# A change to a kernel

A Trainium2 kernel in Tile. Each change is traced through the code before it is run; then its result is given, and at the end why.

## The inputs

From the reference program:

~~~python
kernel_name = 'mk_adaln_ffn_d1_seqx_r4_f74301'
_drawn_inputs = setup_inputs
def setup_inputs(seed: int=0):
    np.random.seed(seed)
    _w = jnp.asarray
    def _rec_inputs():
        import jax
        import jax.numpy as jnp
        _rk = jax.random.key(seed)
        x = -1.394e-06 + 0.9999 * jax.random.normal(jax.random.fold_in(_rk, 1), (16, 256, 512), jnp.float32)
        _lenS = 256 - jax.random.randint(jax.random.fold_in(_rk, 7), (16,), 0, max(1, 256 // 4) + 1, jnp.int32)
        _lenS2 = 256 - jax.random.randint(jax.random.fold_in(_rk, 8), (16,), 0, max(1, 256 // 4) + 1, jnp.int32)
        cond_2048 = -0.00499425 + 1.0058 * jax.random.normal(jax.random.fold_in(_rk, 11), (16, 512), jnp.float32)
        return (x, cond_2048)
    x, cond_2048 = _rec_inputs()
    def _L0_cond_setup():
        import jax, jax.numpy as jnp
        import numpy as np
        B, T, D = (16, 128, 512)
        key = jax.random.key(seed)
        k0, k1, k2, k3 = jax.random.split(key, 4)
        scale = 1.0 / np.sqrt(D)
        return {'initial_state': jax.random.normal(k0, (B, D), jnp.float32), 'inputs': jax.random.normal(k1, (B, T, D), jnp.float32), 'W_ih': jax.random.normal(k2, (D, 3 * D), jnp.float32) * scale, 'W_hh': jax.random.normal(k3, (D, 3 * D), jnp.float32) * scale, 'b_ih': jnp.zeros((3 * D,), jnp.float32), 'b_hh': jnp.zeros((3 * D,), jnp.float32)}
    _L0_cond_all = _L0_cond_setup()
    _L0_cond_in = {k: v for k, v in _L0_cond_all.items() if k in ('W_ih', 'W_hh', 'b_ih', 'b_hh')}
    del _L0_cond_all
    def _L0_ffn_setup():
        import jax, jax.numpy as jnp
        import numpy as np
        IN_F, OUT_F = (512, 512)
        N_EXPERTS, RANK, TOP_K = (8, 128, 2)
        key = jax.random.key(seed)
        k_x, k_r, k_a, k_b = jax.random.split(key, 4)
        hidden_states = jax.random.normal(k_x, (4, 1024, IN_F), dtype=jnp.float32)
        router_w = jax.random.normal(k_r, (IN_F, N_EXPERTS), dtype=jnp.float32) * IN_F ** (-0.5)
        Wa = jax.random.normal(k_a, (N_EXPERTS, IN_F, RANK), dtype=jnp.float32) * IN_F ** (-0.5)
        Wb = jax.random.normal(k_b, (N_EXPERTS, RANK, OUT_F), dtype=jnp.float32) * RANK ** (-0.5)
        return {'hidden_states': hidden_states, 'router_w': router_w, 'Wa': Wa, 'Wb': Wb}
    _L0_ffn_all = _L0_ffn_setup()
    _L0_ffn_in = {k: v for k, v in _L0_ffn_all.items() if k in ('router_w', 'Wa', 'Wb')}
    del _L0_ffn_all
    return {'x': x, 'cond_2048': cond_2048, 'L0_cond_W_ih': _L0_cond_in['W_ih'], 'L0_cond_W_hh': _L0_cond_in['W_hh'], 'L0_cond_b_ih': _L0_cond_in['b_ih'], 'L0_cond_b_hh': _L0_cond_in['b_hh'], 'L0_ffn_router_w': _L0_ffn_in['router_w'], 'L0_ffn_Wa': _L0_ffn_in['Wa'], 'L0_ffn_Wb': _L0_ffn_in['Wb']}
def setup_inputs(seed=0):
    import zlib
    import numpy as np
    out = dict(_drawn_inputs(seed))
    spreads = {'L0_cond_b_ih': (0.0, 0.1), 'L0_cond_b_hh': (0.0, 0.1)}
    factors = {}
    for name, (base, spread) in spreads.items():
        noise = np.random.default_rng([zlib.crc32(name.encode()), seed]).standard_normal(out[name].shape)
        drawn = base * np.exp(spread * noise) if base else spread * noise
        out[name] = jnp.asarray(drawn.astype(out[name].dtype))
    for name, factor in factors.items():
        out[name] = (out[name] * factor).astype(out[name].dtype)
    return out
~~~

## The kernel

This version passes the check below.

~~~python
from contextlib import ExitStack
import concourse.bass as bass
import concourse.tile as tile
from concourse import mybir
from concourse.masks import make_identity, make_upper_triangular
from concourse._compat import with_exitstack
FP = mybir.dt.float32
I32 = mybir.dt.int32
ORDER = mybir.DependencyInfo(
    mybir.DependencyClass.NoSync, mybir.DependencyReason.DATA
)
SYNC = mybir.DependencyInfo(
    mybir.DependencyClass.Sync, mybir.DependencyReason.DATA
)
AF = mybir.ActivationFunctionType
ALU = mybir.AluOpType
AX = mybir.AxisListType
PSUM = bass.MemoryType.PSUM
P = 128
TS = 8
CHUNKS = [7, 11, 7, 4]
U = 64
LAG = 10
EARLY = list(range(82, 128, 4))
ROOM = {
    "ps": 3, "xg": 4, "wa": 3, "wb": 3, "xt": 2, "at": 2, "yg": 2, "xr": 3, "a": 1, "aT": 1,
    "hc": 1, "load": 2, "copy": 2, "turn": 2, "early": 2,
}
def keep_order(tc):
    last = {}
    for ins in list(tc.nc.cur_bb.bb.instructions):
        if ins.engine in last:
            tc.add_manual_dep(ins, last[ins.engine], ORDER, reason="order")
        last[ins.engine] = ins.name
@with_exitstack
def gru_moe_kernel(
    ctx: ExitStack,
    tc: tile.TileContext,
    x: bass.AP,
    cond: bass.AP,
    w_ih: bass.AP,
    w_hh: bass.AP,
    b_ih: bass.AP,
    b_hh: bass.AP,
    router_w: bass.AP,
    wa: bass.AP,
    wb: bass.AP,
    out: bass.AP,
):
    nc = tc.nc
    pe, dve, act, pool, sp = nc.tensor, nc.vector, nc.scalar, nc.gpsimd, nc.sync
    B, T, D = x.shape
    E, _, R = wa.shape
    NJ = D // P
    NQ = P // 32
    NB = T // TS
    NM = TS // 2
    G = 3 * D
    HE = E // 2
    NU = P // U
    def n_units(k):
        return (2 * P * k + (U - 1) * E) // U
    def slabs_of(k):
        return (n_units(k) + NU - 1) // NU
    const = ctx.enter_context(tc.tile_pool(name="const", bufs=1))
    xp = ctx.enter_context(tc.tile_pool(name="xp", bufs=2))
    xtp = ctx.enter_context(tc.tile_pool(name="xtp", bufs=3))
    stp = ctx.enter_context(tc.tile_pool(name="stp", bufs=3))
    rwp = ctx.enter_context(tc.tile_pool(name="rwp", bufs=2))
    chk = ctx.enter_context(tc.tile_pool(name="chk", bufs=2))
    slb = ctx.enter_context(tc.tile_pool(name="slb", bufs=4))
    dram = ctx.enter_context(
        tc.tile_pool(name="dram", bufs=2, space=bass.MemoryType.DRAM)
    )
    dramc = ctx.enter_context(
        tc.tile_pool(name="dramc", bufs=1, space=bass.MemoryType.DRAM)
    )
    moe = ctx.enter_context(tc.tile_pool(name="moe", bufs=2))
    ps_g = ctx.enter_context(tc.tile_pool(name="ps_g", bufs=1, space=PSUM))
    ps_b = ctx.enter_context(tc.tile_pool(name="ps_b", bufs=3, space=PSUM))
    ps_r = ctx.enter_context(tc.tile_pool(name="ps_r", bufs=1, space=PSUM))
    def big(name):
        return ps_b.tile([P, 512], FP, tag="big", name=name)
    xs = {}
    def load_x(i):
        xt = xp.tile([P, NM, P], FP, tag="x", name=f"x_{i}")
        for j in range(NJ):
            for s in range(2):
                p0 = 32 * j + 16 * s
                sp.dma_start(
                    xt[p0 : p0 + B],
                    x[:, i * TS + s : (i + 1) * TS : 2, j * P : (j + 1) * P],
                )
        xs[i] = xt
    load_x(0)
    h0 = const.tile([P, P], FP, name="h0")
    dve.memset(h0, 0.0)
    for j in range(NJ):
        act.dma_start(
            h0[32 * j + 16 : 32 * j + 32, :], cond[:, j * P : (j + 1) * P]
        )
    b_rows = {}
    for side, src in enumerate((b_ih, b_hh)):
        for g in (0, 2, 1):
            tag = ("xg", "wbg")[side]
            b_rows[side, g] = slb.tile(
                [1, D], FP, tag=tag, bufs=(4, 3)[side], name=f"b_{side}_{g}"
            )
            act.dma_start(b_rows[side, g], src[None, g * D : (g + 1) * D])
    def load_w(name, src):
        w = const.tile([P, NQ, G], FP, name=name)
        for q in range(NQ):
            for j in range(NJ):
                d0 = j * P + q * 32
                sp.dma_start(w[32 * j : 32 * j + 32, q, :], src[d0 : d0 + 32, :])
        return w
    wih = load_w("wih", w_ih)
    whh = load_w("whh", w_hh)
    load_x(1)
    wr_sb = const.tile([P, NQ, E], FP, name="wr_sb")
    wa_sb = const.tile([P, NQ, E, R], FP, name="wa_sb")
    wb_sb = const.tile([P, E, D], FP, name="wb_sb")
    zero = const.tile([P, 512], FP, name="zero")
    pool.memset(zero, 0.0)
    ones = const.tile([P, 1], FP, name="ones")
    pool.memset(ones, 1.0)
    half = const.tile([P, 1], FP, name="half")
    pool.memset(half, 0.5)
    ident = const.tile([P, P], FP, name="ident")
    make_identity(nc, ident)
    upper = const.tile([P, P], FP, name="upper")
    make_upper_triangular(nc, upper, val=1.0, diag=False)
    ones_sq = const.tile([P, P], FP, name="ones_sq")
    pool.memset(ones_sq, 1.0)
    KM = max(CHUNKS)
    SM = max(slabs_of(k) for k in CHUNKS)
    UM = NU * SM
    pages = const.tile([P, NU * KM], FP, name="pages")
    for k in range(NU * KM):
        pool.memset(pages[:, k : k + 1], float(U * k))
    count = const.tile([P, UM], FP, name="count")
    for k in range(UM):
        pool.memset(count[:, k : k + 1], float(k))
    before = const.tile([P, E, E], FP, name="before")
    pool.memset(before, 0.0)
    for e in range(1, E):
        pool.memset(before[:, e, 0:e], 1.0)
    x_slots = [
        dramc.tile([SM * P, D], FP, name=f"x_slots_{n}") for n in range(2)
    ]
    x_users = [[], []]
    n_slots = [max(slabs_of(k) for k in CHUNKS[n::2]) for n in range(2)]
    def clear(n, k):
        ins = sp.dma_start(x_slots[n][k * P : (k + 1) * P, :], zero).ins
        x_users[n].append(ins.name)
    hists = []
    for n in range(3):
        hist = const.tile([P, TS, NQ, 48], FP, name=f"hist_{n}")
        pool.memset(hist, 0.0)
        hists.append(hist)
    rt = ps_r.tile([P, 512], FP, name="rt")
    pe.matmul(rt, lhsT=zero[:, 0:P], rhs=zero, start=True, stop=True)
    banks = []
    for n in range(2):
        pair = []
        for what in ("rn", "z"):
            g = ps_g.tile([P, 512], FP, name=f"{what}_{n}")
            for j in range(NJ):
                pe.matmul(
                    g[32 * j : 32 * j + 32, :], lhsT=zero[:, 0:32], rhs=zero,
                    start=True, stop=True,
                )
            pair.append(g)
        banks.append(pair)
    bias = const.tile([P, 4, P], FP, name="bias")
    bias_ps = big("bias_ps")
    for n, parts in enumerate((((0, 0), (1, 0)), ((1, 2),), ((0, 2),), ((0, 1), (1, 1)))):
        for k, (side, g) in enumerate(parts):
            for j in range(NJ):
                pe.matmul(
                    bias_ps[32 * j : 32 * j + 32, n * P : (n + 1) * P],
                    lhsT=ones_sq[0:1, 0:32],
                    rhs=b_rows[side, g][:, j * P : (j + 1) * P],
                    start=(k == 0), stop=(k == len(parts) - 1),
                )
    act.copy(bias.rearrange("p g d -> p (g d)"), bias_ps)
    xts = {}
    early = {}
    seeds = []
    def seed(m):
        if m < T // 2:
            src = early.pop(m) if m in EARLY else bias
            for n, b in enumerate((src[:, 0:3, :], src[:, 3:4, :])):
                b = b.rearrange("p g d -> p (g d)")
                ins = act.copy(banks[m % 2][n][:, 0 : b.shape[1]], b).ins
                if seeds:
                    tc.add_manual_dep(ins, seeds[-1].name, SYNC, reason="seen")
                seeds.append(ins)
    def trans_x(m):
        if m < T // 2 and m not in EARLY:
            xt = xtp.tile([P, NQ, 32], FP, tag="xT", name=f"xT_{m}")
            dve.transpose(
                xt.rearrange("p q c -> p (q c)"), xs[m // NM][:, m % NM, :]
            )
            xts[m] = xt
    def gate_in(m, q, seen=None):
        if m in EARLY:
            return
        w = wih[:, q, :].rearrange("p (g j d) -> p g j d", g=3, j=NJ)
        rn, zb = banks[m % 2]
        for j in range(NJ):
            pe.matmul(
                rn[32 * j : 32 * j + 32, 0 : 3 * P].rearrange(
                    "p (g d) -> p g d", g=3
                )[:, 0:3:2, :],
                lhsT=xts[m][:, q, :], rhs=w[:, 0:3:2, j, :],
                start=False, stop=(q == NQ - 1), skip_group_check=True,
            )
        for j in range(NJ):
            ins = pe.matmul(
                zb[32 * j : 32 * j + 32, 0:P],
                lhsT=xts[m][:, q, :], rhs=w[:, 1, j, :],
                start=False, stop=(q == NQ - 1), skip_group_check=True,
            ).ins
            if seen is not None and j == 0:
                tc.add_manual_dep(ins, seen.name, SYNC, reason="seen")
    def softmax(i, lg, nrm):
        rn = moe.tile([P, 1], FP, tag="rn", name=f"rn_{i}")
        dve.tensor_scalar_max(rn, nrm, 2e-12)
        dve.reciprocal(rn, rn)
        ls = moe.tile([P, E], FP, tag="ls", name=f"ls_{i}")
        dve.tensor_scalar_mul(ls, lg[:, 0:E], rn)
        mx = moe.tile([P, 1], FP, tag="mx", name=f"mx_{i}")
        dve.reduce_max(mx, ls, axis=AX.X)
        dve.tensor_scalar_mul(mx, mx, -1.0)
        ex = moe.tile([P, E], FP, tag="ex", name=f"ex_{i}")
        sm = moe.tile([P, 1], FP, tag="sm", name=f"sm_{i}")
        act.activation(ex, ls, AF.Exp, bias=mx, accum_out=sm)
        return ex, sm
    def top2(i, ex, sm, mask, cb):
        pr = moe.tile([P, 14], FP, tag="pr", name=f"pr_{i}")
        pool.memset(pr[:, E:14], 2.0)
        rs = moe.tile([P, 1], FP, tag="rs", name=f"rs_{i}")
        dve.reciprocal(rs, sm)
        dve.tensor_scalar_mul(pr[:, 0:E], ex, rs)
        m8 = moe.tile([P, 8], FP, tag="m8", name=f"m8_{i}")
        dve.max(m8, pr)
        rp = moe.tile([P, 14], FP, tag="rp", name=f"rp_{i}")
        dve.match_replace(rp, m8, pr, -1.0)
        s2 = moe.tile([P, 1], FP, tag="s2", name=f"s2_{i}")
        dve.tensor_scalar(s2, m8[:, 6:7], m8[:, 7:8], 2.0, ALU.add, ALU.mult)
        dve.reciprocal(s2, s2)
        dve.tensor_scalar(mask, rp[:, 0:E], 0.0, None, ALU.is_lt)
        dve.scalar_tensor_tensor(cb, pr[:, 0:E], s2, mask, ALU.mult, ALU.mult)
    class Piece:
        def __init__(self, gap=1, cost=0.0, pe=(), then=(), takes="", gives=""):
            self.gap, self.cost = gap, cost
            self.pe, self.then = list(pe), list(then)
            self.takes, self.gives = takes.split(), gives.split()
    def tokens(h, q, c):
        b0 = 16 + 4 * c
        return h[:, :, q, b0 : b0 + 4].rearrange("p t b -> p b t")
    def router(h):
        for q in range(NQ):
            for c in range(NJ):
                pe.matmul(
                    rt[32 * c : 32 * c + E, 0:32].rearrange("p (b t) -> p b t", t=TS),
                    lhsT=wr_sb[:, q, :], rhs=tokens(h, q, c),
                    start=(q == 0), stop=(q == NQ - 1),
                )
    class Early:
        def __init__(self, m):
            self.m, self.x = m, None
        def load(self):
            m = self.m
            if self.x is not None:
                return
            self.x = slb.tile([P, D], FP, tag="yg1", bufs=2, name=f"xe_{m}")
            for j in range(NJ):
                for s in range(2):
                    p0 = 32 * j + 16 * s
                    sp.dma_start(
                        self.x[p0 : p0 + B, 0:P],
                        x[:, 2 * m + s, j * P : (j + 1) * P],
                    )
        def turn(self):
            self.xt = slb.tile([P, NQ, 32], FP, tag="at", bufs=2, name=f"xTe_{self.m}")
            dve.transpose(self.xt.rearrange("p q c -> p (q c)"), self.x[:, 0:P])
        def into(self, what, q):
            if what == "rn" and q == 0:
                self.ps = big(f"gi_{self.m}").rearrange("p (g d) -> p g d", g=4)
            w = wih[:, q, :].rearrange("p (g j d) -> p g j d", g=3, j=NJ)
            for j in range(NJ):
                g = self.ps[32 * j : 32 * j + 32]
                if what == "rn":
                    pe.matmul(
                        g[:, 0:3:2, :], lhsT=self.xt[:, q, :], rhs=w[:, 0:3:2, j, :],
                        start=(q == 0), stop=(q == NQ - 1),
                    )
                else:
                    pe.matmul(
                        g[:, 3, :], lhsT=self.xt[:, q, :], rhs=w[:, 1, j, :],
                        start=(q == 0), stop=(q == NQ - 1),
                    )
        def keep(self):
            gi = slb.tile([P, 4, P], FP, tag="yg0", bufs=2, name=f"ge_{self.m}")
            act.copy(gi[:, 0, :], self.ps[:, 0, :])
            act.copy(gi[:, 2:4, :], self.ps[:, 2:4, :])
            pool.tensor_copy(gi[:, 1, :], bias[:, 1, :])
            pool.tensor_add(gi[:, 0, :], gi[:, 0, :], bias[:, 0, :])
            pool.tensor_add(gi[:, 2:4, :], gi[:, 2:4, :], bias[:, 2:4, :])
            self.gi = gi
        def store(self):
            self.dram = dramc.tile([P, 4, P], FP, name=f"gd_{self.m}")
            sp.dma_start(self.dram, self.gi)
            at_step(2 * self.m - 16, self.back)
        def back(self):
            early[self.m] = moe.tile([P, 4, P], FP, tag="gl", name=f"gl_{self.m}")
            sp.dma_start(early[self.m], self.dram)
        def plan(self):
            pieces = [
                Piece(then=[("load",)], takes="early"),
                Piece(gap=2, then=[("turn",)], takes="at"),
            ] + [
                Piece(gap=0, cost=c, pe=[("into", what, q)])
                for what, c in (("rn", 0.43), ("z", 0.22))
                for q in range(NQ)
            ] + [Piece(then=[("store",)], gives="early")]
            pieces[2].gap, pieces[2].takes = 1, ["ps"]
            pieces[9].then, pieces[9].gives = [("keep",)], ["ps", "at"]
            return pieces
    earlies = [Early(m) for m in EARLY]
    for a in earlies[0:2]:
        a.load()
    for j in range(NJ):
        sp.dma_start(
            wr_sb[32 * j : 32 * j + 32, :, :],
            router_w[j * P : (j + 1) * P, :].rearrange("(q c) e -> c q e", c=32),
        )
        for q in range(NQ):
            d0 = j * P + q * 32
            sp.dma_start(
                wa_sb[32 * j : 32 * j + 32, q, :, :],
                wa[:, d0 : d0 + 32, :].rearrange("e c r -> c e r"),
            )
    sp.dma_start(wb_sb, wb.rearrange("e r f -> r e f"))
    class Chunk:
        def __init__(self, c, k):
            self.c, self.k = c, k
            self.n_slabs = slabs_of(k)
            self.mask = chk.tile([P, KM + 1, E], FP, tag="mask", name=f"mask_{c}")
            self.pre = chk.tile([P, KM + 1, E], FP, tag="pre", name=f"pre_{c}")
            self.cb = chk.tile([P, KM, E], FP, tag="cb", name=f"cb_{c}")
            pool.memset(self.pre[:, 0, :], 0.0)
            pool.memset(self.mask[:, k, :], 0.0)
            self.x = x_slots[c % 2]
            self.y = dramc.tile([self.n_slabs * P, D], FP, name=f"y_slots_{c}")
            self.rows = []
            self.scatters, self.loads = [], []
        def ranks(self):
            c, k = self.c, self.k
            ps = rt
            n = k * E
            pe.matmul(
                ps[:, 0 : n + E], lhsT=ones_sq,
                rhs=self.pre[:, 0 : k + 1, :].rearrange("p k e -> p (k e)"),
                start=True, stop=False,
            )
            pe.matmul(
                ps[:, 0 : n + E], lhsT=upper,
                rhs=self.mask[:, 0 : k + 1, :].rearrange("p k e -> p (k e)"),
                start=False, stop=True,
            )
            self.rank = chk.tile([P, KM + 1, E], FP, tag="rank", name=f"rk_{c}")
            dve.tensor_copy(
                self.rank[:, 0 : k + 1, :].rearrange("p k e -> p (k e)"),
                ps[:, 0 : n + E],
            )
        def places(self):
            c, k = self.c, self.k
            n = NU * k
            full = chk.tile([P, E, NU * KM], FP, tag="full", bufs=1, name=f"full_{c}")
            dve.tensor_tensor(
                full[:, :, 0:n],
                self.rank[:, k, :, None].broadcast_to([P, E, n]),
                pages[:, None, 0:n].broadcast_to([P, E, n]),
                ALU.is_gt,
            )
            t8 = chk.tile([P, E], FP, tag="t8", name=f"t8_{c}")
            dve.reduce_sum(t8, full[:, :, 0:n], axis=AX.X)
            self.t8 = t8
        def places2(self):
            c, k, t8 = self.c, self.k, self.t8
            tri = chk.tile([P, E, E], FP, tag="tri", name=f"tri_{c}")
            dve.tensor_tensor(
                tri, before, t8[:, None, :].broadcast_to([P, E, E]), ALU.mult
            )
            first = chk.tile([P, E], FP, tag="first", name=f"first_{c}")
            dve.reduce_sum(first, tri, axis=AX.X)
            slot = chk.tile([P, KM, E], FP, tag="slot", name=f"slot_{c}")
            sv = slot[:, 0:k, :]
            dve.scalar_tensor_tensor(
                sv, first[:, None, :].broadcast_to([P, k, E]), float(U),
                self.rank[:, 0:k, :], ALU.mult, ALU.add,
            )
            dve.scalar_tensor_tensor(
                sv, sv, 1.0, self.mask[:, 0:k, :], ALU.add, ALU.mult
            )
            self.first, self.sv = first, sv
        def places3(self):
            c, k, sv = self.c, self.k, self.sv
            self.hi = chk.tile([P, KM], FP, tag="hi", name=f"hi_{c}")
            dve.reduce_max(self.hi[:, 0:k], sv, axis=AX.X)
            lo = chk.tile([P, KM], FP, tag="lo", name=f"lo_{c}")
            dve.reduce_sum(lo[:, 0:k], sv, axis=AX.X)
            dve.tensor_sub(lo[:, 0:k], lo[:, 0:k], self.hi[:, 0:k])
            self.idx = []
            for v, what in ((self.hi, "ihi"), (lo, "ilo")):
                ix = chk.tile([P, KM], I32, tag=what, bufs=3, name=f"{what}_{c}")
                dve.tensor_scalar(
                    ix[:, 0:k], v[:, 0:k], -1.0, 0.0, ALU.add, ALU.max
                )
                self.idx.append(ix)
        def experts(self):
            c, S = self.c, NU * self.n_slabs
            end = chk.tile([P, E], FP, tag="end", name=f"end_{c}")
            dve.tensor_add(end, self.first, self.t8)
            past = chk.tile([P, UM, E - 1], FP, tag="past", bufs=1, name=f"past_{c}")
            dve.tensor_tensor(
                past[:, 0:S, :],
                end[:, None, 0 : E - 1].broadcast_to([P, S, E - 1]),
                count[:, 0:S, None].broadcast_to([P, S, E - 1]),
                ALU.is_le,
            )
            ef = chk.tile([P, UM], FP, tag="ef", name=f"ef_{c}")
            dve.reduce_sum(ef[:, 0:S], past[:, 0:S, :], axis=AX.X)
            self.expert = chk.tile([P, UM], I32, tag="expert", name=f"expert_{c}")
            dve.tensor_copy(self.expert[:, 0:S], ef[:, 0:S])
        def weights(self):
            c, k = self.c, self.k
            eq = chk.tile([P, KM, E], FP, tag="eq", name=f"eq_{c}")
            dve.tensor_tensor(
                eq[:, 0:k, :], self.sv,
                self.hi[:, 0:k, None].broadcast_to([P, k, E]), ALU.is_equal,
            )
            dve.tensor_mul(eq[:, 0:k, :], eq[:, 0:k, :], self.cb[:, 0:k, :])
            whi = chk.tile([P, KM], FP, tag="whi", bufs=3, name=f"whi_{c}")
            dve.reduce_sum(whi[:, 0:k], eq[:, 0:k, :], axis=AX.X)
            wlo = chk.tile([P, KM], FP, tag="wlo", bufs=3, name=f"wlo_{c}")
            dve.reduce_sum(wlo[:, 0:k], self.cb[:, 0:k, :], axis=AX.X)
            dve.tensor_sub(wlo[:, 0:k], wlo[:, 0:k], whi[:, 0:k])
            self.w = [whi, wlo]
        def fetch(self, k):
            ht = moe.tile([P, D], FP, tag="ht2", bufs=2, name=f"ht2_{self.c}_{k}")
            sp.dma_start(ht, self.rows[k].rearrange("b t d -> (b t) d"))
            self.ht = getattr(self, "ht", {})
            self.ht[k] = ht
        def scatter(self, k):
            for ix in self.idx:
                ins = pool.indirect_dma_start(
                    out=self.x[:, :],
                    out_offset=bass.IndirectOffsetOnAxis(ap=ix[:, k : k + 1], axis=0),
                    in_=self.ht[k][:, :],
                    in_offset=None,
                    bounds_check=SM * P - 1,
                    oob_is_err=False,
                ).ins
                key = f"scatter_{self.c}"
                if self.scatters:
                    tc.declare_no_dep(ins, group=key, reason="different slots")
                tc.add_to_no_dep_group(key, ins)
                for name in x_users[self.c % 2]:
                    tc.add_manual_dep(ins, name, SYNC, reason="slots")
                self.scatters.append(ins.name)
        def plan(self):
            k = self.k
            pieces = [
                Piece(gap=7, cost=0.9, pe=[("ranks",)],
                      then=[("places",), ("places2",)]),
                Piece(then=[("places3",)]),
                Piece(then=[("experts",)]),
                Piece(then=[("weights",)]),
            ] + [Piece() for _ in range(k - 2)]
            pieces[0].then[:0] = [("fetch", m) for m in range(2)]
            for m in range(k):
                pieces[2 + m].then.append(("scatter", m))
                if m + 2 < k:
                    pieces[2 + m].then.append(("fetch", m + 2))
            return pieces
    class Route:
        def __init__(self, i, hist, rows, chunk, k):
            self.i, self.hist, self.rows = i, hist, rows
            self.chunk, self.k = chunk, k
        def keep(self):
            hd = dram.tile([B, TS, D], FP, tag="H", bufs=14, name=f"H_{self.i}")
            for j in range(NJ):
                for s in range(2):
                    p0 = 32 * j + 16 * s
                    sp.dma_start(
                        hd[:, s:TS:2, j * P : (j + 1) * P],
                        self.rows[p0 : p0 + B, s:TS:2, :],
                    )
            self.chunk.rows.append(hd)
        def fetch(self):
            self.ht = moe.tile([P, D], FP, tag="ht", name=f"ht_{self.i}")
            sp.dma_start(
                self.ht, self.chunk.rows[self.k].rearrange("b t d -> (b t) d")
            )
        def logits(self):
            router(self.hist)
        def soft0(self):
            self.lg = moe.tile([P, 32], FP, tag="lgs", name=f"lg_{self.i}")
            dve.transpose(self.lg, rt[:, 0:32])
        def norm(self):
            i = self.i
            ss = moe.tile([P, 1], FP, tag="ss", name=f"ss_{i}")
            act.activation(self.ht, self.ht, AF.Square, accum_out=ss)
            self.nrm = moe.tile([P, 1], FP, tag="nrm", name=f"nrm_{i}")
            pool.tensor_tensor(self.nrm, ss, half, ALU.pow)
        def soft1(self):
            self.ex, self.sm = softmax(self.i, self.lg, self.nrm)
        def soft2(self):
            ch, k = self.chunk, self.k
            top2(self.i, self.ex, self.sm, ch.mask[:, k, :], ch.cb[:, k, :])
            pool.tensor_add(ch.pre[:, k + 1, :], ch.pre[:, k, :], ch.mask[:, k, :])
        def plan(self):
            return [
                Piece(then=[("keep",)]),
                Piece(cost=0.35, pe=[("logits",)], then=[("fetch",), ("soft0",)]),
                Piece(gap=2, then=[("norm",)]),
                Piece(then=[("soft1",)]),
                Piece(then=[("soft2",)]),
            ]
    class Slab:
        def __init__(self, chunk, n):
            self.chunk, self.n = chunk, n
            self.name = f"{chunk.c}_{n}"
        def load(self):
            n, ch = self.n, self.chunk
            self.xg = slb.tile([P, P // 32, P], FP, tag="xg", name=f"xg_{self.name}")
            for j in range(NJ):
                ins = sp.dma_start(
                    self.xg[32 * j : 32 * j + 32],
                    ch.x[n * P : (n + 1) * P, j * P : (j + 1) * P].rearrange(
                        "(g s) d -> s g d", s=32
                    ),
                ).ins
                for name in ch.scatters:
                    tc.add_manual_dep(ins, name, SYNC, reason="slots")
                ch.loads.append(ins.name)
            if n == ch.n_slabs - 1:
                x_users[ch.c % 2] = ch.loads
        def expert(self, u):
            k = NU * self.n + u
            return pool.value_load(
                self.chunk.expert[0:1, k : k + 1], min_val=0, max_val=E - 1
            )
        def weights_a(self):
            self.wa = slb.tile(
                [P, NU, NQ, R], FP, tag="wag", bufs=3, name=f"wag_{self.name}"
            )
            for u in range(NU):
                e = self.expert(u)
                pool.tensor_copy(
                    self.wa[:, u, :, :],
                    wa_sb[:, :, bass.ds(e, 1), :].rearrange("p q e r -> p (q e) r"),
                )
        def weights_b(self):
            self.wb = slb.tile([P, NU, D], FP, tag="wbg", bufs=3, name=f"wbg_{self.name}")
            for u in range(NU):
                e = self.expert(u)
                pool.tensor_copy(
                    self.wb[:, u, :],
                    wb_sb[:, bass.ds(e, 1), :].rearrange("p e f -> p (e f)"),
                )
        def turn(self):
            self.xt = slb.tile([P, NQ, P], FP, tag="xgT", bufs=2, name=f"xgT_{self.name}")
            dve.transpose(
                self.xt.rearrange("p q (g s) -> p g q s", s=32),
                self.xg.rearrange("p g (q c) -> p g q c", c=32),
            )
        def down(self, u):
            if u == 0:
                self.ps = big(f"at_ps_{self.name}")
            us = slice(U * u, U * u + U)
            for q in range(NQ):
                for c in range(NJ):
                    c32 = slice(32 * c, 32 * c + 32)
                    pe.matmul(
                        self.ps[c32, us], lhsT=self.wa[:, u, q, c32],
                        rhs=self.xt[:, q, us], start=(q == 0), stop=(q == NQ - 1),
                    )
        def mid(self):
            self.at = slb.tile([P, P], FP, tag="at", bufs=2, name=f"at_{self.name}")
            act.copy(self.at, self.ps[:, 0:P])
        def up(self, n):
            if n == 0:
                self.ps = big(f"y_ps_{self.name}")
            half = slice(n * (D // 2), (n + 1) * (D // 2))
            for c in range(NJ):
                c32 = slice(32 * c, 32 * c + 32)
                pe.matmul(
                    self.ps[c32, half], lhsT=self.at[:, c32],
                    rhs=self.wb[:, 32 * c // U, half],
                    start=True, stop=True,
                )
        def store(self):
            n = self.n
            y = slb.tile([P, D], FP, tag="y", bufs=2, name=f"y_{self.name}")
            act.copy(y, self.ps)
            sp.dma_start(self.chunk.y[n * P : (n + 1) * P, :], y)
        def plan(self):
            return [
                Piece(then=[("load",)], takes="xg load", gives="load"),
                Piece(gap=2, then=[("weights_a",)], takes="wa copy", gives="copy"),
                Piece(then=[("weights_b",)], takes="wb copy", gives="copy"),
                Piece(then=[("turn",)], takes="xt turn", gives="xg turn"),
                Piece(cost=0.45, pe=[("down", 0)], takes="ps"),
                Piece(gap=0, cost=0.45, pe=[("down", 1)], then=[("mid",)],
                      takes="at", gives="ps xt wa"),
                Piece(cost=0.43, pe=[("up", 0)], takes="ps"),
                Piece(gap=0, cost=0.43, pe=[("up", 1)], then=[("store",)],
                      gives="ps wb at"),
            ]
    class Combine:
        def __init__(self, i, chunk, k):
            self.i, self.chunk, self.k = i, chunk, k
        def load(self):
            i, ch = self.i, self.chunk
            self.xr = moe.tile([P, D], FP, tag="xr", bufs=3, name=f"xr_{i}")
            sp.dma_start(self.xr, x[:, i * TS : (i + 1) * TS, :])
            self.y = []
            for n, ix in enumerate(ch.idx):
                y = slb.tile([P, D], FP, tag=f"yg{n}", bufs=2, name=f"yg_{i}_{n}")
                pool.indirect_dma_start(
                    out=y[:, :],
                    out_offset=None,
                    in_=ch.y[:, :],
                    in_offset=bass.IndirectOffsetOnAxis(
                        ap=ix[:, self.k : self.k + 1], axis=0
                    ),
                    bounds_check=ch.n_slabs * P - 1,
                    oob_is_err=False,
                )
                self.y.append(y)
        def add(self, n):
            i, k, o = self.i, self.k, self.xr
            dve.scalar_tensor_tensor(
                o, self.y[n], self.chunk.w[n][:, k : k + 1], o, ALU.mult, ALU.add
            )
            if n:
                sp.dma_start(out[:, i * TS : (i + 1) * TS, :], o)
        def plan(self):
            return [
                Piece(then=[("load",)], takes="xr yg"),
                Piece(gap=3, then=[("add", 0)], takes="turn", gives="turn"),
                Piece(then=[("add", 1)], takes="turn", gives="turn xr yg"),
            ]
    class Moe:
        def __init__(self, i, hist):
            self.i, self.hist = i, hist
            self.ps = {}
        def prep(self):
            i = self.i
            self.hc = moe.tile([P, NQ, P], FP, tag="hc", bufs=1, name=f"hc_{i}")
            for q in range(NQ):
                pool.tensor_copy(
                    self.hc[:, q, :].rearrange("p (b t) -> p b t", t=TS),
                    self.hist[:, :, q, 16:32].rearrange("p t b -> p b t"),
                )
            self.sq = moe.tile([P, NQ, P], FP, tag="ht", name=f"sq_{i}")
            pool.tensor_mul(self.sq, self.hc, self.hc)
        def load(self):
            i = self.i
            self.xr = moe.tile([P, D], FP, tag="xr", bufs=3, name=f"xr_{i}")
            sp.dma_start(self.xr, x[:, i * TS : (i + 1) * TS, :])
        def route(self):
            router(self.hist)
            for q in range(NQ):
                for c in range(NJ):
                    pe.matmul(
                        rt[32 * c : 32 * c + 1, 32:64],
                        lhsT=ones, rhs=self.sq[:, q, 32 * c : 32 * c + 32],
                        start=(q == 0), stop=(q == NQ - 1),
                    )
        def soft1(self):
            i = self.i
            self.lg = moe.tile([P, 2, 32], FP, tag="lg", name=f"lg_{i}")
            dve.transpose(self.lg.rearrange("p n e -> p (n e)"), rt[:, 0:64])
            self.nrm = moe.tile([P, 1], FP, tag="nrm", name=f"nrm_{i}")
            pool.tensor_tensor(self.nrm, self.lg[:, 1, 0:1], half, ALU.pow)
        def soft2(self):
            self.ex, self.sm = softmax(self.i, self.lg[:, 0, :], self.nrm)
        def soft3(self):
            i = self.i
            mask = moe.tile([P, E], FP, tag="mask", name=f"mask_b{i}")
            self.cb = moe.tile([P, E], FP, tag="cb", name=f"cb_b{i}")
            top2(i, self.ex, self.sm, mask, self.cb)
            self.a, self.aT = {}, {}
        def down(self, s, q):
            if q == 0:
                self.ps["a", s] = big(f"a_ps_{self.i}_{s}")
            for c in range(NJ):
                c32 = slice(32 * c, 32 * c + 32)
                pe.matmul(
                    self.ps["a", s][c32, :],
                    lhsT=self.hc[:, q, c32],
                    rhs=wa_sb[:, q, s * HE : (s + 1) * HE, :].rearrange(
                        "p e r -> p (e r)"
                    ),
                    start=(q == 0),
                    stop=(q == NQ - 1),
                )
        def scale(self, s):
            e4 = slice(s * HE, (s + 1) * HE)
            self.a[s] = moe.tile([P, HE, R], FP, tag="ht", name=f"a_{self.i}_{s}")
            dve.tensor_mul(
                self.a[s],
                self.ps.pop(("a", s)).rearrange("p (e r) -> p e r", e=HE),
                self.cb[:, e4, None].broadcast_to([P, HE, R]),
            )
        def trans(self, s):
            ps = big(f"aT_ps_{self.i}_{s}")
            for k in range(HE):
                pe.transpose(
                    ps[:, k * P : (k + 1) * P], self.a[s][:, k, :], ident
                )
            self.ps["t", s] = ps
        def evict(self, s):
            self.aT[s] = moe.tile([P, HE, P], FP, tag="ht2", name=f"aT_{self.i}_{s}")
            act.copy(
                self.aT[s].rearrange("p e t -> p (e t)"),
                self.ps.pop(("t", s)),
            )
        def up(self, e):
            if e == 0:
                self.ps["o"] = big(f"o_ps_{self.i}")
            for c in range(NJ):
                c32 = slice(32 * c, 32 * c + 32)
                pe.matmul(
                    self.ps["o"][c32, :],
                    lhsT=self.aT[e // HE][:, e % HE, c32],
                    rhs=wb_sb[:, e, :],
                    start=(e == 0),
                    stop=(e == E - 1),
                )
        def store(self):
            i = self.i
            dve.tensor_add(self.xr, self.ps.pop("o"), self.xr)
            sp.dma_start(out[:, i * TS : (i + 1) * TS, :], self.xr)
        def plan(self):
            pieces = [
                Piece(then=[("prep",)], takes="hc a"),
                Piece(cost=0.6, pe=[("route",)], then=[("soft1",)], gives="a"),
                Piece(cost=0.86, pe=[("down", 0, 0)], then=[("soft2",)], takes="ps"),
                Piece(cost=0.86, pe=[("down", 0, 1)], then=[("soft3",)], takes="a"),
                Piece(gap=0, cost=0.86, pe=[("down", 0, 2)]),
                Piece(gap=0, cost=0.86, pe=[("down", 0, 3)], then=[("scale", 0)],
                      gives="ps"),
            ] + [Piece(gap=0, cost=0.86, pe=[("down", 1, q)]) for q in range(NQ)] + [
                Piece(cost=0.6, pe=[("trans", 0)], then=[("evict", 0)],
                      takes="ps aT", gives="ps"),
                Piece(cost=0.6, pe=[("trans", 1)], then=[("evict", 1)],
                      takes="ps", gives="ps a hc"),
            ] + [Piece(gap=0, cost=0.86, pe=[("up", e)]) for e in range(E)]
            pieces[6].takes = ["ps"]
            pieces[9].then, pieces[9].gives = [("scale", 1)], ["ps"]
            pieces[12].gap, pieces[12].takes = 1, ["ps"]
            pieces[14].then, pieces[14].takes = [("load",)], ["xr"]
            pieces[19].then, pieces[19].gives = [("store",)], "ps aT xr".split()
            return pieces
    def h_in(hist, t):
        return hist[:, t, :, 0:32] if t % 2 == 0 else hist[:, t, :, 16:48]
    def step(i, t, hT, hrow, rows, first=None):
        rn, zb = banks[(i * NM + t // 2) % 2]
        def new(what, bufs=3):
            return stp.tile([P, P], FP, tag=what, bufs=bufs, name=f"{what}_{i}_{t}")
        def w(q, j):
            return whh[:, q, :].rearrange("p (g j d) -> p g j d", g=3, j=NJ)[:, :, j, :]
        def into_rn(q):
            for j in range(NJ):
                pe.matmul(
                    rn[32 * j : 32 * j + 32, 0 : 2 * P].rearrange(
                        "p (g d) -> p g d", g=2
                    ),
                    lhsT=hT[:, q, :], rhs=w(q, j)[:, 0:3:2, :],
                    start=False, stop=(q == NQ - 1), skip_group_check=True,
                )
        def into_z(q):
            for j in range(NJ):
                pe.matmul(
                    zb[32 * j : 32 * j + 32, 0:P],
                    lhsT=hT[:, q, :], rhs=w(q, j)[:, 1, :],
                    start=False, stop=(q == NQ - 1), skip_group_check=True,
                )
        if first is not None:
            for q in range(NQ):
                first(q)
                into_rn(q)
                into_z(q)
        else:
            for q in range(NQ):
                into_rn(q)
        r = new("r", 4)
        act.activation(r, rn[:, 0:P], AF.Tanh, scale=0.5)
        if first is None:
            for q in range(NQ):
                into_z(q)
        z = new("z", 4)
        seen = act.activation(z, zb[:, 0:P], AF.Tanh, scale=0.5).ins
        n = new("n")
        dve.scalar_tensor_tensor(n, r, 1.0, rn[:, P : 2 * P], ALU.add, ALU.mult)
        dve.scalar_tensor_tensor(n, n, 0.5, rn[:, 2 * P : 3 * P], ALU.mult, ALU.add)
        act.activation(n, n, AF.Tanh)
        zh = new("zh", 2)
        dve.scalar_tensor_tensor(zh, z, 1.0, hrow, ALU.add, ALU.mult)
        m = new("m", 2)
        dve.scalar_tensor_tensor(m, z, 1.0, n, ALU.subtract, ALU.mult)
        hn = rows[:, t, :]
        dve.scalar_tensor_tensor(hn, zh, 0.5, m, ALU.mult, ALU.subtract)
        hist = hists[i % 3]
        lo = 16 if t % 2 == 0 else 0
        dve.transpose(
            hist[:, t, :, lo : lo + 32], hn.rearrange("p (q c) -> p q c", q=NQ)
        )
        return h_in(hist, t), seen
    def back(hT, name):
        hrow = stp.tile([P, P], FP, tag="h", name=name)
        dve.transpose(hrow.rearrange("p (q c) -> p q c", q=NQ), hT)
        return hrow
    dve.tensor_scalar_mul(h0, h0, 2.0)
    h0T = const.tile([P, NQ, 48], FP, name="h0T")
    pool.memset(h0T, 0.0)
    dve.transpose(h0T[:, :, 0:32], h0.rearrange("p (q c) -> p q c", q=NQ))
    hT = h0T[:, :, 16:48]
    hrow = back(hT, "h_first")
    trans_x(0)
    trans_x(1)
    seed(0)
    seed(1)
    for m, q in [(0, q) for q in range(NQ)] + [(1, q) for q in range(NQ - 1)]:
        gate_in(m, q)
    def arrive(q):
        cut = 2 * D
        dve.tensor_scalar_mul(whh[:, q, 0:cut], whh[:, q, 0:cut], 0.5)
        act.mul(whh[:, q, cut:G], whh[:, q, cut:G], 0.5)
        if q:
            idle = big(f"idle_{q}")
            for _ in range(2):
                for j in range(NJ):
                    pe.matmul(
                        idle[32 * j : 32 * j + 32, :], lhsT=zero[:, 0:32], rhs=zero,
                        start=True, stop=True,
                    )
    agents = []
    starts = {}
    room = dict(ROOM)
    ends = [TS * sum(CHUNKS[: c + 1]) for c in range(len(CHUNKS))]
    ready = [e + LAG + k for e, k in zip(ends, CHUNKS)]
    n_slabs = [slabs_of(k) for k in CHUNKS]
    def at_step(n, make):
        starts.setdefault(n, []).append(make)
    def begin(agent, rank, by=None):
        agent.place, agent.by = rank, by
        agent.todo = agent.plan()
        agent.since = now
        agents.append(agent)
        agents.sort(key=lambda a: a.place)
    chunks = []
    def slabs(c):
        ch = chunks[c]
        by = ready[c + 1] + 5 if c + 1 < len(CHUNKS) else T + 2
        ch.left = n_slabs[c]
        for n in range(n_slabs[c]):
            begin(Slab(ch, n), 1 + c, by)
    def combines(ch):
        k0 = ends[ch.c] // TS - ch.k
        for n in range(ch.k):
            at_step(
                now + 1 + n * (3 if now < T - TS else 1),
                lambda n=n: begin(Combine(k0 + n, ch, n), 8),
            )
    for c, k in enumerate(CHUNKS):
        at_step(ends[c] - k * TS, lambda c=c, k=k: chunks.append(Chunk(c, k)))
        at_step(ready[c], lambda c=c: slabs(c))
    at_step(2, lambda: [begin(a, 20) for a in earlies])
    for n in range(2):
        for k in range(n_slots[n]):
            at_step(6 + k + n * n_slots[0], lambda n=n, k=k: clear(n, k))
    credit = 0.0
    def choose(spare):
        nonlocal credit
        rates = {}
        for a in agents:
            if a.by is not None:
                rates[a.by] = rates.get(a.by, 0.0) + sum(p.cost for p in a.todo)
        credit += sum(r / max(1, by - now) for by, r in rates.items())
        credit = min(credit, 1.3) if now <= T else 3.5
        spent = 0.0
        picked = []
        stuck = set()
        for a in agents:
            gap = now - a.since
            while a.todo and a.todo[0].gap <= gap:
                p = a.todo[0]
                key = (a.place, len(a.todo)) if a.place else None
                if key in stuck or any(room[x] < 1 for x in p.takes):
                    break
                if p.cost and a.by is not None:
                    if spent + p.cost > spare and credit < 0.5 * p.cost:
                        break
                    credit -= p.cost
                if isinstance(a, Early) and spent + p.cost > spare:
                    break
                spent += p.cost
                for x in p.takes:
                    room[x] -= 1
                picked.append((a, p))
                a.todo.pop(0)
                a.since = now
                gap = 0
            if a.todo and a.place:
                stuck.add((a.place, len(a.todo)))
        return picked
    def advance(phase, picked):
        for a, p in picked:
            for what, *args in (p.then if phase else p.pe):
                getattr(a, what)(*args)
            if phase:
                for x in p.gives:
                    room[x] += 1
        if phase:
            for a in [a for a in agents if not a.todo]:
                agents.remove(a)
                if isinstance(a, Slab):
                    a.chunk.left -= 1
                    if not a.chunk.left:
                        combines(a.chunk)
    def new_rows(i):
        rows = rwp.tile([P, TS, P], FP, tag="rows", name=f"rows_{i}")
        dve.memset(rows[0:1, 0, 0:1], 0.0)
        return rows
    n_sparse = sum(CHUNKS)
    now = 0
    rows_next = new_rows(0)
    for i in range(NB):
        rows, rows_next = rows_next, None
        for t in range(TS):
            for make in starts.pop(now, []):
                make()
            now += 1
            m = i * NM + t // 2
            hT, seen = step(i, t, hT, hrow, rows, arrive if now == 1 else None)
            if m == 0:
                if t == 0:
                    gate_in(1, NQ - 1, seen)
            elif m + 1 < T // 2:
                q = 0 if t % 2 == 0 else 2
                gate_in(m + 1, q)
                gate_in(m + 1, q + 1, seen)
            picked = choose(1.8 if m + 1 in EARLY else 0.5)
            advance(0, picked)
            hrow = back(hT, f"h_{i}_{t}")
            advance(1, picked)
            if t % 2 == 0:
                trans_x(m + 2)
            else:
                seed(m + 2)
            if t == 3 and i + 2 < NB:
                load_x(i + 2)
            if t == TS - 2:
                rows_next = new_rows(i + 1)
        if i < n_sparse:
            ch = chunks[-1]
            k = i - (ends[ch.c] // TS - ch.k)
            begin(Route(i, hists[i % 3], rows, ch, k), 0)
            if k == ch.k - 1:
                begin(ch, 0)
        else:
            begin(Moe(i, hists[i % 3]), 10 + i, T + 4)
    while agents or starts:
        for make in starts.pop(now, []):
            make()
        now += 1
        picked = choose(0.0)
        advance(0, picked)
        advance(1, picked)
    keep_order(tc)
_INS = [
    "x",
    "cond_2048",
    "L0_cond_W_ih",
    "L0_cond_W_hh",
    "L0_cond_b_ih",
    "L0_cond_b_hh",
    "L0_ffn_router_w",
    "L0_ffn_Wa",
    "L0_ffn_Wb",
]
_OUTS = [((16, 256, 512), "float32")]
def kernel(**inputs):
    import numpy as _np
    import concourse.bacc as _bacc
    import concourse.tile as _tile
    from concourse import mybir as _mybir
    from concourse.bass_utils import run_bass_kernel_spmd as _run
    nc = _bacc.Bacc("TRN2", target_bir_lowering=False, num_devices=1)
    arrays, args = {}, []
    for name in _INS:
        a = _np.ascontiguousarray(inputs[name])
        arrays[f"in_{name}_dram"] = a
        args.append(
            nc.dram_tensor(
                f"in_{name}_dram", a.shape, _mybir.dt.from_np(a.dtype), kind="ExternalInput"
            ).ap()
        )
    for i, (shape, dtype) in enumerate(_OUTS):
        dt = _mybir.dt.from_np(_np.dtype(dtype))
        args.append(nc.dram_tensor(f"out_{i}_dram", shape, dt, kind="ExternalOutput").ap())
    with _tile.TileContext(nc) as tc:
        gru_moe_kernel(tc, *args)
    r = _run(nc, [arrays], core_ids=[0])
    got = tuple(r.results[0][f"out_{i}_dram"] for i in range(len(_OUTS)))
    return got[0]
~~~

## The check

Each version is built for the chip and then run in the instruction-level simulator with its race detector on. The run must end, and the outputs must be finite and agree with the reference within bounds. A version can fail by a data race, a semaphore race, a deadlock, NaN or inf, wrong values, a read of memory that it has not written, or a refusal by the build. The simulator fills memory that was never written with NaN and refuses most reads of bytes that still belong to an earlier tile. Tile gives a tile its slot at its first write; tiles of one tag take their slots in the order in which the code first writes them, while other ready work may be reordered; a deadlock over slots is found when the kernel is built.

## Change 1, to the kernel above

~~~diff
--- before.py
+++ after.py
@@ -18,10 +18,11 @@
 PSUM = bass.MemoryType.PSUM
 P = 128
 TS = 8
-CHUNKS = [7, 11, 7, 4]
+LOG = []
+CHUNKS = [6, 9, 7, 4, 3]
 U = 64
 LAG = 10
-EARLY = list(range(82, 128, 4))
+EARLY = list(range(104, 128, 2))
 ROOM = {
     "ps": 3, "xg": 4, "wa": 3, "wb": 3, "xt": 2, "at": 2, "yg": 2, "xr": 3, "a": 1, "aT": 1,
     "hc": 1, "load": 2, "copy": 2, "turn": 2, "early": 2,
@@ -921,6 +922,7 @@
                 gap = 0
             if a.todo and a.place:
                 stuck.add((a.place, len(a.todo)))
+        LOG.append((now,spent,credit,[(type(a).__name__+str(getattr(a,'name',getattr(a,'i',''))),str(p.pe or '')+str(p.then or '')) for a,p in picked]))
         return picked
     def advance(phase, picked):
         for a, p in picked:
~~~

### Trace

1. Hunks in order.
 - `LOG = []`: host list.
 - `CHUNKS = [6, 9, 7, 4, 3]`: alters KM, SM, `x_slots`, the `chk` tags, and the steps of scatter, slab and combine.
 - `EARLY = list(range(104, 128, 2))`: alters which m skip `trans_x`/`gate_in`, the steps of `Early.back`, tag "gl" (pool `moe`, `bufs=2`), and the spare passed to `choose`.
 - `LOG.append(...)` in `choose`: strings only.

2. LOG. It reads `now`, `spent`, `credit`, `picked`, all bound by then, and emits no instruction. Closed.

3. Sizes. The chunk sum stays 29, so `n_sparse` is unchanged. `n_units(k)` = (256k+504)//64 = 4k+7, so slabs = 2k+4: 16, 22, 18, 12, 10. KM falls from 11 to 9 and SM from 26 to 22, so tiles shrink. `n_slots` = [18, 22] covers chunks 0, 2, 4 and 1, 3. Clears run from step 6 to 45. Chunk 0 is begun at 48 and its first scatter comes after 55. Every slot row that a slab loads is zeroed first.

4. Does the fifth chunk reuse a slot too soon? ends = 48, 120, 176, 208, 232; ready = 64, 139, 193, 222, 245. `ihi`, `ilo`, `whi`, `wlo` have `bufs=3`, so chunk 4 takes chunk 1's. Chunk 4's `ranks` has gap 7 from 232: step 239, then `places3` at 240. Chunk 1's slabs aim at `ready[2] + 5` = 198, and nine combines three steps apart end near 228 to 235. `expert` has two slots: chunk 4 writes at 241 after chunk 2's slabs, which aim at 227. The margins are thin but positive on these estimates; the exact schedule is not formed by hand.

5. Do the twelve `Early` agents store in time? `store` registers `at_step(2 * self.m - 16, self.back)`, for 104 at step 192. Cost per agent is 4×0.43+4×0.22 = 2.6, about six steps at spare 0.5, beginning at step 2. Roughly eight finish before slabs start at 64, so 104, 106 and 108 are certainly stored. The later ones have idle steps and the 1.8 spare from 206; probably in time.

6. How many "gl" tiles live at once? `back` does `moe.tile([P, 4, P], FP, tag="gl", ...)` then `sp.dma_start(early[self.m], self.dram)` at loop index 2m-16. The readers are the copies in `seed(m)`, called as `seed(m + 2)` on odd t, so at index 2(m-2)+1 = 2m-3. Life: 13 indices.
 - Before: m = 82, 86, 90. Loads at 148, 156, 164; `seed(82)` at 161. The third load follows the release of the first, so two slots serve.
 - After: m = 104, 106, 108. Loads at 192, 196, 200; `seed(104)` at 205. The load of gl_108 is written before the last reader of gl_104.

7. Is that only a delay, with SP waiting for the ACT copies of `seed(104)`? It is, unless something before those copies on ACT needs an SP transfer issued after gl_108. `keep_order` ties every instruction to its predecessor on the same engine, so no SP load may overtake gl_108.
 Route 24 is begun at the end of i=24 with `now` = 200, having i=24 < 29. Its gaps are 1, 1, 2: `keep` in index 200, `fetch` in index 201, `norm` in index 203. `fetch` is `sp.dma_start(self.ht, ...)`, after gl_108 on SP. `norm` is `act.activation(self.ht, self.ht, AF.Square, ...)`, before the copies of index 205 on ACT.
 The cycle:
 - gl_108's load waits for gl_104's slot, hence for ACT `seed(104)`;
 - `seed(104)` waits by ACT order for `norm` of Route 24;
 - `norm` needs `ht` from Route 24's `fetch`;
 - `fetch` waits by SP order for gl_108's load.
 Nothing breaks it.

8. Can a resource hold move Route 24? Its pieces have empty `takes`, `by` is None and place is 0, so `choose` picks it first, with no credit test. The timing is fixed, and so is the cycle.

9. Are values otherwise sound? All EARLY m are even and use `banks[0]`; odd m keep `trans_x` and `gate_in`, and `bias` is seeded for them. No value fault shows here.

10. Weighing: step 4's thin margins and step 5's estimates are only possible faults. Step 7's cycle rests on fixed step numbers and two "gl" slots, and holds on every schedule that respects the order edges. The forecast is a deadlock over slots, found when the kernel is built.

Verdict before the run: it deadlocks (chance of passing: 4 in 100).

### Result

The version deadlocked.

~~~text
DeadlockException: Deadlock detected!
Tile gl_108_20263 (needed by I-20264, InstDMACopy from kernel.py::320) is waiting for a slot of tag 'gl' of pool 'moe' (bufs=2); all of that tag's slots are held by gl_104_19298, gl_106_19762.
If the tiles on a line above must be live at the same time, raise bufs= for their tag or give some of them another tag.
  line 1022, in kernel: with _tile.TileContext(nc) as tc:
~~~

## Trying a fix

Step 7 found this fault: gl_108 waits while gl_104 and gl_106 hold both `gl` slots. The repair must place each third load after the first's `seed`. Starting `back` eight indices before 2m does so; two extra slots would cost 4 KiB per partition.

~~~diff
--- before.py
+++ after.py
@@ -315,5 +315,5 @@
             self.dram = dramc.tile([P, 4, P], FP, name=f"gd_{self.m}")
             sp.dma_start(self.dram, self.gi)
-            at_step(2 * self.m - 16, self.back)
+            at_step(2 * self.m - 8, self.back)
         def back(self):
             early[self.m] = moe.tile([P, 4, P], FP, tag="gl", name=f"gl_{self.m}")
~~~

Loads now fall at 200, 204 and 208, while `seed(104)` is written at 205, so gl_108 follows its slot's last reader by three indices, as gl_90 did before the change; the spacing repeats through 126. Each load has five indices before its reader, which waits anyway, and `store` gains eight. The thin margins of step 4 on `ihi` and `expert` remain the main risk of a hidden deadlock; a pass is likelier. Chance of passing: 80 in 100.

The patched version passed the check.

The pass confirms that loads at 200, 204 and 208 get by with two slots, and that no other deadlock remains in the patched version; the patched version was not run on a chip. The patch cures the fault for the check and keeps the new `CHUNKS`, `EARLY` and `LOG`. It gives up lead: each load is written five indices before its reader instead of 13. The word "must" in the try is too strong: by the code, two extra slots would put each fifth load (208) after the first tile's `seed` (205) with the lead of 13 kept, if SBUF has the room. That version was not run.

## Why change 1 failed

A slot is freed once every use of its tile is done, which here means its last reader, and `keep_order` lets no later DMA on SP pass a load that waits for one. A load written ahead of that reader can then hold back what the reader's own engine needs first. Before the change, m four apart put each third load after the first tile's last reader.

On a chip. The build stops while the instructions are being ordered, so no program exists and nothing reaches a chip.

The trace in hindsight. The forecast was right. Steps 6 and 7 decided it, step 6 with the load and reader indices and step 7 with the cycle through Route 24; the message confirms the waiting tile and both holders.

Step 5's guess that later `Early` agents store "probably in time" is now settled: the exception arises at the `with` line, after the whole kernel was traced, so no `early.pop(m)` missed its tile. Step 4's thin margins rested on estimates. The patched version passes with `bufs=3` on `ihi`, `ilo`, `whi` and `wlo` and two slots for `expert`, so they brought no second failure there.

To carry over. When a change shortens the spacing of prefetches that share a tag, lengthens their lead or lowers `bufs`, compare each load's position with the last reader of the tile `bufs` loads earlier. Where a load precedes that reader, look for a chain of same-engine order edges and data dependences by which the reader waits for work queued behind the load.
